# A change to a kernel

A Trainium2 kernel in raw Bass. Each change is traced through the code before it is run; then its result is given, and at the end why.

## The inputs

From the reference program:

~~~python
kernel_name = 'mk_xattn_ffn_d1_seqx_r4_51f25f'
~~~

The reference program's inputs, by name, type and shape:

~~~text
x: float32 [4, 512, 512]
itok_BxS_13_99985: int32 [4, 512]
ctx_2048: float32 [4, 512, 512]
L0_ffn_router_w: float32 [8, 512]
L0_ffn_wg: float32 [8, 512, 512]
L0_ffn_wu: float32 [8, 512, 512]
L0_ffn_wd: float32 [8, 512, 512]
~~~

## The kernel

This version passes the check below. Parts that the changes do not touch are left out, as marked.

~~~python
from contextlib import ExitStack
import concourse.bass as bass
from concourse import mybir
ALU = mybir.AluOpType
ACT = mybir.ActivationFunctionType
X = mybir.AxisListType.X
F32 = mybir.dt.float32
F32R = mybir.dt.float32r
BF16 = mybir.dt.bfloat16
F16 = mybir.dt.float16
I16 = mybir.dt.int16
I32 = mybir.dt.int32
U32 = mybir.dt.uint32
P = 128
N = 2048
D = 512
K = D // P
TILES = N // P
E1, E2 = 4, 8
B1 = TILES + E1 - 1
B2 = TILES + E2 - 1
MATS = 3 * E2
ID_STEP = 25000 // E1
EPS = 1e-5
QMAX = 127.0
CAP = N + P
FILLER_BLOCK = E2 * CAP
SCRATCH_ROWS = FILLER_BLOCK + P
ROW = D + 8
RSTD, INV, SCALE, NEG, TOKEN, CUBE = range(D, D + 6)
BEYOND = 1.0e9
EARLY, EARLY_AFTER = 5, 14
FULL = 9
RUNS = 2 * E2 + 1
DVE_COLS = 512
RING, ROWS = 4, 3
WARM_UP = (4, 5, 4)
TICKS, STEPS = B1 + 1, B2 + 5
SIZES = 3
GROUPS = [range(0, 3), range(3, EARLY), range(EARLY, FULL), range(9, 11), range(11, 15), range(15, 19), range(19, B2)]
EXTRA = (21, 22)
ORDER = [m for m in range(MATS) if m not in EXTRA]
ABOVE = 2
assert len(ORDER) == TICKS + ABOVE
SUM_PIECES = 4
# ... lines 46 to 51 stand in the diff
EXTRA_SCALES = {FIRST_PIECE[i] + SUM_PIECES + 1 + j: (i, j) for i in range(2) for j in range(SCALE_PIECES)}
EXTRA_CUT = {FIRST_PIECE[i] + SUM_PIECES + 1 + SCALE_PIECES: i for i in range(2)}
def moe_program(nc, x_in, tokens_in, ctx_in, router_in, weights_in, out):
    with ExitStack() as whole:
        stack = [whole]
        def sb(name, shape, dt):
            return stack[-1].enter_context(nc.sbuf_tensor(name, shape, dt))
        def sem(name):
            return whole.enter_context(nc.semaphore(name))
        x1_rows = nc.dram_tensor("x1_rows", [SCRATCH_ROWS, ROW], F32).ap()
        bank = [whole.enter_context(nc.psum_tensor(f"bank{i}", [P, D], F32)) for i in range(8)]
        ternary = sb("ternary", [P, MATS * K * D], BF16)
        staged = [sb(f"staged{i}", [P, K * D], F32) for i in range(2)]
        x = [sb(f"x{i}", [P, D], F32) for i in range(RING)]
        hT_hi = sb("hT_hi", [P, D], F32R)
        p = sb("p", [P, D], F32)
        pT_hi, pT_lo = sb("pT_hi", [P, D], F32R), sb("pT_lo", [P, D], F32R)
        row = [sb(f"row{i}", [P, ROW], F32) for i in range(ROWS)]
        squares = sb("squares", [P, D], F32)
        x1T = sb("x1T", [P, D], F32)
        filler = sb("filler", [P, ROW], F32)
        ident = sb("ident", [P, P], F32)
        ident16 = sb("ident16", [P, P], BF16)
        before = sb("before", [P, P], F32)
        before16 = sb("before16", [P, P], BF16)
        from16 = sb("from16", [P, P], BF16)
        ones = sb("ones", [P, P], F32)
        ones16 = sb("ones16", [P, P], BF16)
        iota_i = sb("iota_i", [P, P], I32)
        part_of_block = iota_i[:, :].bitcast(F32)
        iota = sb("iota", [P, P], F32)
        iota16 = sb("iota16", [P, P], F16)
        half_powers = sb("half_powers", [P, 2], F32)
        minus_one = sb("minus_one", [P, B2], F32)
        token1 = sb("token1", [P, TILES], F32)
        token1_i = sb("token1_i", [P, TILES], I32)
        token_ids = sb("token_ids", [P, TILES], I32)
        at_least = sb("at_least", [P, (E1 + 1) * TILES], F32)
        member = sb("member", [P, E1 * TILES], F32)
        scan = sb("scan", [P, E1 * TILES], F32)
        earlier = sb("earlier", [P, E1 * TILES], F32)
        placed = sb("placed", [P, E1 * TILES], F32)
# ... lines 94 to 96 left out
        small = sb("small", [P, 7, E1], F32)
        started1 = sb("started1", [P, B1 * (E1 - 1)], F32)
# ... lines 99 to 147 left out
        with ExitStack() as inner:
            stack.append(inner)
            h = sb("h", [P, D], F32)
            hT_lo = sb("hT_lo", [P, D], F32R)
            ctx_hi = sb("ctx_hi", [P, E1 * K * D], F32R)
            ctx_lo = sb("ctx_lo", [P, E1 * K * D], F32R)
# ... lines 154 to 161 left out
        def spare(matrix, n, dt):
            first = matrix * K * D
            return ternary[:, first:first + n].bitcast(dt)
        row_hot = spare(12, TILES * P, F16).rearrange("p (t r) -> p t r", t=TILES)
        block_hot = spare(13, TILES * B1, F16).rearrange("p (t b) -> p t b", t=TILES)
        ones_wide = spare(14, 2 * E1 * TILES, F32)
        ctx_raw = [spare(16 + 2 * e, 2 * K * D, F32) for e in range(E1)]
# ... lines 169 to 172 left out
        extra = ctx_raw[E1 - 1]
        def cols_of(slots, col, n=1):
            if slots[0] < EARLY:
                tile, first = staged[slots[0] // 3], slots[0] % 3
            else:
                tile, first = late_rows, slots[0] - EARLY
            if len(slots) == 1:
                return tile[:, first * ROW + col:first * ROW + col + n]
            three = tile[:, first * ROW:(first + len(slots)) * ROW].rearrange("p (s c) -> p s c", c=ROW)
            return three[:, :, col:col + n]
        hT_ps, pT_ps, x1T_ps, y_ps = bank[0], bank[1], bank[2], bank[3]
        a_ps = [bank[4], bank[5]]
# ... lines 185 to 195 left out
        ctx_in_sem = [sem(f"ctx_in{e}") for e in range(E1)]
        ctx_hi_ready, ctx_lo_ready = sem("ctx_hi_ready"), sem("ctx_lo_ready")
# ... lines 198 to 206 left out
        abs_ready, mean_ready, w_mean_ready, w_scale_ready = (
            sem(n) for n in ("abs_ready", "mean_ready", "w_mean_ready", "w_scale_ready"))
# ... lines 209 to 215 left out
        h_ready, hT_ready, hT_hi_ready, hT_lo_ready = (sem(n) for n in ("h_ready", "hT_ready", "hT_hi_ready", "hT_lo_ready"))
        a_ready, sil_ready, p_ready = (sem(n) for n in ("a_ready", "sil_ready", "p_ready"))
# ... lines 218 to 222 left out
        ranked, index_ready, counted, counts_read = (sem(n) for n in ("ranked", "index_ready", "counted", "counts_read"))
        store_at_ready = sem("store_at_ready")
        row_out = [sem(f"row_out{i}") for i in range(ROWS)]
        filler_out, bound_ready, filled = sem("filler_out"), sem("bound_ready"), sem("filled")
        slots_ready, experts2_ready, blocks_ready = (sem(n) for n in ("slots_ready", "experts2_ready", "blocks_ready"))
        spread_ready, by_slot_ready = sem("spread_ready"), sem("by_slot_ready")
        x1_in = [sem(f"x1_in{s}") for s in range(B2)]
        sizes = sem("sizes")
        t8_ready, tT_ready, qT_ready = (sem(n) for n in ("t8_ready", "tT_ready", "qT_ready"))
        g_ready, u_ready, relu_ready, relu2_ready = (sem(n) for n in ("g_ready", "u_ready", "relu_ready", "relu2_ready"))
        prod_ready, amax_ready, inv_ready, r_scale_ready, out_scale_ready = (
            sem(n) for n in ("prod_ready", "amax_ready", "inv_ready", "r_scale_ready", "out_scale_ready"))
        r8_ready, rT_ps_ready, rT_ready = (sem(n) for n in ("r8_ready", "rT_ps_ready", "rT_ready"))
        d_ready, out_ready, out_done = sem("d_ready"), sem("out_ready"), sem("out_done")
        POOL_TILES = 3
        def landed(b):
            return 16 * (b // ROWS + 1)
        def group_of(s):
            return next(i for i, slots in enumerate(GROUPS) if s in slots)
        block = whole.enter_context(nc.Block())
        @block.sync
        def _(sp):
            sp.dma_start(token_ids[:, :], tokens_in).then_inc(token_in, 16)
            sp.dma_start(router[:, :], router_in).then_inc(router_landed, 16)
            def load_context(e):
                sp.dma_start(ctx_raw[e], ctx_in[e]).then_inc(ctx_in_sem[e], 16)
            def load_weights(i):
                if i in (2, 3):
                    sp.dma_start(staged_of(i), weights_in[ORDER[i]]).then_inc(staged_early_in[i - 2], 16)
                    return
                if i >= 4:
                    last = i - 4 if i < 6 else i - 2
                    sp.wait_ge(dve_part, last + 1)
                    sp.wait_ge(act_part, last + 1)
                sp.dma_start(staged_of(i), weights_in[ORDER[i]]).then_inc(staged_in[i % 2], 16)
            load_context(0)
            load_weights(0)
# ... lines 260 to 275 stand in the diff
                    sp.wait_ge(extra_part, SCALE_PIECES)
                    sp.dma_start(extra, weights_in[EXTRA[1]]).then_inc(extra_in, 16)
            def load(s):
                first = sp.value_load(base[s >= EARLY][s:s + 1, 0:1], min_val=0, max_val=SCRATCH_ROWS - P)
                sp.dma_start(cols_of([s], 0, ROW), x1_rows[bass.ds(first, P)]).then_inc(x1_in[s], 16)
            sp.wait_ge(slots_ready, 1)
            for b in range(EARLY_AFTER - ROWS + 1, EARLY_AFTER + 1):
                sp.wait_ge(row_out[b % ROWS], landed(b))
            for s in range(EARLY):
                if s % 3 == 0:
                    sp.wait_ge(dve_part, len(ORDER) - 1 + s // 3)
                    sp.wait_ge(act_part, len(ORDER) - 1 + s // 3)
                load(s)
            def fill(e):
                last = sp.value_load(bound[0:1, e:e + 1], min_val=0, max_val=FILLER_BLOCK - P)
                sp.dma_start(x1_rows[bass.ds(last, P)], filler[:, :]).then_inc(filled, 16)
            sp.wait_ge(bound_ready, 1)
            for e in range(E2 // 2):
                fill(e)
            sp.wait_ge(slots_ready, 2)
            for b in range(B1 - ROWS, B1):
                sp.wait_ge(row_out[b % ROWS], landed(b))
            sp.wait_ge(y_ready, B1)
            for s in range(EARLY, FULL):
                load(s)
            for e in range(E2 // 2, E2):
                fill(e)
            sp.wait_ge(filled, E2 * 16)
            sp.wait_ge(filler_out, 16)
            for s in range(FULL, B2):
                load(s)
        @block.gpsimd
        def _(pool):
            pool.iota(iota_i[:, :], [[1, P]], base=0, channel_multiplier=0).then_inc(made, 1)
            pool.iota(token1_i[:, :], [[P, TILES]], base=1, channel_multiplier=1).then_inc(made, 1)
# ... lines 311 to 350 left out
            def gather(b):
                if not 0 <= b < B1:
                    return
                if b >= RING:
                    pool.wait_ge(x1_ready, b - RING + 1)
                pool.indirect_dma_start(x[b % RING][:, :], None, x_in,
                                        bass.IndirectOffsetOnAxis(ap=gather1[:, b:b + 1], axis=0),
                                        bounds_check=N - 1, oob_is_err=False).then_inc(x_in_sem[b % RING], 16)
# ... lines 359 to 361 left out
            def inverse_deviation(b):
                if not 0 <= b < B1:
                    return
                if b >= 2:
                    pool.wait_ge(p_ready, b - 1)
                pool.wait_ge(var_ready, b + 1)
                pool.tensor_tensor(rstd1[b % 2][:, :], var_eps[b % 2][:, :], half_powers[:, 0:1], ALU.pow)\
                    .then_inc(rstd1_ready, 1)
# ... lines 370 to 373 left out
                pool.wait_ge(squares_ready, b + 1)
                pool.tensor_scalar(s[:, 2:3], s[:, 1:2], 1e-10 / D, 1e-10 * EPS, ALU.mult, ALU.add).then_inc(norm2, 1)
                pool.tensor_copy(r[:, TOKEN:TOKEN + 1].bitcast(I32), gather1[:, b:b + 1]).then_inc(norm2, 1)
                pool.wait_ge(norm2, 7 * b + 1)
                pool.wait_ge(largest_ready, b + 1)
                pool.tensor_tensor(r[:, RSTD:INV + 1], s[:, 2:4], half_powers[:, :], ALU.pow).then_inc(norm2, 1)
                pool.wait_ge(norm2, 7 * b + 3)
                pool.tensor_scalar(r[:, SCALE:SCALE + 1], r[:, INV:INV + 1], r[:, RSTD:RSTD + 1], QMAX,
                                   ALU.min, ALU.mult).then_inc(norm2, 1)
                pool.tensor_scalar(s[:, 4:5], r[:, INV:INV + 1], s[:, 3:4], r[:, RSTD:RSTD + 1],
                                   ALU.mult, ALU.mult).then_inc(norm2, 1)
                pool.wait_ge(norm2, 7 * b + 5)
                pool.tensor_scalar(s[:, 4:5], s[:, 4:5], 1.0, 1.0 / QMAX, ALU.max, ALU.mult).then_inc(norm2, 1)
                pool.wait_ge(norm2, 7 * b + 6)
                pool.tensor_scalar(r[:, CUBE:CUBE + 1], s[:, 4:5], s[:, 4:5], s[:, 4:5],
                                   ALU.mult, ALU.mult).then_inc(norm2, 1)
            def place(b):
                if not 0 <= b < B1:
                    return
                if b >= ROWS:
                    pool.wait_ge(row_out[b % ROWS], landed(b - ROWS))
                pool.wait_ge(index_ready, b + 1)
                pool.tensor_scalar(store_at[b % ROWS][:, :], index_f[b % 2][:, :], pad1[:, b:b + 1], None, ALU.add)\
                    .then_inc(store_at_ready, 1)
            def store(b):
                if not 0 <= b < B1:
                    return
                pool.wait_ge(store_at_ready, b + 1)
                pool.wait_ge(norm2, 7 * b + 7)
                pool.indirect_dma_start(x1_rows, bass.IndirectOffsetOnAxis(ap=store_at[b % ROWS][:, :], axis=0),
                                        row[b % ROWS][:, :], None, bounds_check=SCRATCH_ROWS - 1, oob_is_err=False)\
                    .then_inc(row_out[b % ROWS], 16)
            pool.wait_ge(sorted1, 1)
            gather(0)
# ... lines 408 to 418 stand in the diff
                if t + 2 >= RING:
                    gather(t + 2)
                quantising(t - 2)
                place(t - 3)
                store(t - 3)
                inverse_deviation(t + 2)
            def factors_of(group):
                slots = list(GROUPS[group])
                few = slice(slots[0], slots[-1] + 1)
                late = slots[0] >= EARLY
                first, n = (EARLY, B2 - EARLY) if late else (0, EARLY)
                gu, gud = (by_slot[late][:, i * n + slots[0] - first:i * n + slots[-1] + 1 - first, None] for i in (0, 1))
                for s in slots:
                    pool.wait_ge(x1_in[s], 16)
                pool.wait_ge(by_slot_ready, late + 1)
                pool.tensor_tensor(cap_scale[:, few, None], cols_of(slots, CUBE), gu, ALU.mult).then_inc(sizes, 1)
                pool.tensor_tensor(down_size[:, few, None], cols_of(slots, CUBE), gud, ALU.mult).then_inc(sizes, 1)
                pool.wait_ge(sizes, SIZES * group + 1)
                pool.tensor_tensor(least_max[:, few], cap_scale[:, few], minus_one[:, few], ALU.pow).then_inc(sizes, 1)
            def output_scale(b):
                pool.wait_ge(sizes, SIZES * (group_of(b) + 1))
                pool.wait_ge(amax_ready, b + 1)
                pool.tensor_scalar(out_scale[:, b:b + 1], fac[b % 2][:, 0:1], least_max[:, b:b + 1],
                                   down_size[:, b:b + 1], ALU.max, ALU.mult).then_inc(out_scale_ready, 1)
            def scatter(b):
                pool.wait_ge(out_ready, b + 1)
                pool.indirect_dma_start(out, bass.IndirectOffsetOnAxis(ap=cols_of([b], TOKEN).bitcast(I32), axis=0),
                                        cols_of([b], 0, D), None, bounds_check=N - 1, oob_is_err=False)\
                    .then_inc(out_done, 16)
            place(B1 - 2)
            factors_of(0)
            quantising(B1 - 1)
            place(B1 - 1)
            store(B1 - 2)
# ... lines 453 to 463 left out
        def _(act):
            act.preload_act_table(ACT.Silu)
            def high_halves(e):
                act.wait_ge(ctx_in_sem[e], 16)
                nc.scalar.activation(ctx_hi[:, e * K * D:(e + 1) * K * D], ctx_raw[e], ACT.Copy)\
                    .then_inc(ctx_hi_ready, 1)
            def sum_abs(i):
                if i >= len(ORDER):
                    return
                m = ORDER[i]
                if m > EXTRA[1]:
                    act.wait_ge(extra_part, SCALE_PIECES * len(EXTRA))
                if i in (2, 3):
                    act.wait_ge(staged_early_in[i - 2], 16)
                else:
                    act.wait_ge(staged_in[i % 2], 16 * (i // 2 + (i < 2)))
                nc.scalar.activation(ternary[:, m * K * D:(m + 1) * K * D], staged_of(i), ACT.Abs,
                                     accum_out=abs_sum[:, 2 * i:2 * i + 1]).then_inc(abs_ready, 1)
            def scale_part(i):
                m = ORDER[i]
                act.wait_ge(w_scale_ready, i + 1)
                nc.scalar.activation(ternary[:, m * K * D + DVE_COLS:(m + 1) * K * D].bitcast(I16),
                                     staged_of(i)[:, DVE_COLS:], ACT.Copy, scale=w_scale[:, m:m + 1])\
                    .then_inc(act_part, 1)
# ... lines 488 to 495 left out
            def scale_piece(x, j):
                m, first, end = EXTRA[x], EXTRA_CUTS[j], EXTRA_CUTS[j + 1]
# ... lines 498 to 502 left out
                nc.scalar.activation(ternary[:, m * K * D + first:m * K * D + end].bitcast(I16),
                                     extra[:, first:end], ACT.Copy, scale=w_scale[:, m:m + 1])\
# ... lines 505 to 519 left out
            def silu(b):
                if not 0 <= b < B1:
                    return
                act.wait_ge(a_ready, b + 1)
# ... lines 524 to 526 left out
                nc.scalar.activation(p[:, :], a_ps[b % 2][:, :], ACT.Silu, scale=rstd1[b % 2][:, :])\
# ... lines 528 to 535 left out
            def evict_hT(b):
# ... lines 537 to 539 left out
                if b >= 1:
                    act.wait_ge(a_ready, b)
                nc.scalar.activation(hT_hi[:, :], hT_ps[:, :], ACT.Copy).then_inc(hT_hi_ready, 1)
            def evict_tT(b):
# ... lines 544 to 548 left out
                else:
                    act.wait_ge(a_ready, B1)
                nc.scalar.activation(qT[b % 2][:, :], tT_ps.bitcast(I16), ACT.Copy).then_inc(qT_ready, 1)
            def relu_square(b):
                if not 0 <= b < B2:
                    return
                act.wait_ge(g_ready, b + 1)
                if b >= 1:
                    act.wait_ge(relu2_ready, b)
                nc.scalar.activation(relu[:, :], g_ps[b % 2][:, :], ACT.Relu).then_inc(relu_ready, 1)
                act.wait_ge(relu_ready, b + 1)
                if b >= 1:
                    act.wait_ge(prod_ready, b)
                nc.scalar.activation(relu2[:, :], relu[:, :], ACT.Square).then_inc(relu2_ready, 1)
            def evict_rT(b):
                if not 0 <= b < B2:
                    return
                act.wait_ge(rT_ps_ready, b + 1)
                if b >= 2:
                    act.wait_ge(d_ready, b - 1)
                nc.scalar.activation(rT[b % 2][:, :], rT_ps.bitcast(I16), ACT.Copy).then_inc(rT_ready, 1)
            def copy_by_slot(late):
                act.wait_ge(blocks_ready, late + 1)
                nc.scalar.activation(by_slot[late][:, :], by_slot_ps[late], ACT.Copy).then_inc(by_slot_ready, 1)
            def quantise_prod(b):
                if not 0 <= b < B2:
                    return
                act.wait_ge(r_scale_ready, b + 1)
                if b >= 1:
                    act.wait_ge(rT_ps_ready, b)
                nc.scalar.activation(r8[:, :], prod[b % 2][:, :], ACT.Copy, scale=fac[b % 2][:, 2:3])\
                    .then_inc(r8_ready, 1)
            high_halves(0)
            sum_abs(0)
            high_halves(1)
            sum_abs(1)
# ... lines 585 to 609 stand in the diff
                sum_abs(t + 1 + ABOVE)
                if t in EXTRA_SUMS:
                    sum_piece(*EXTRA_SUMS[t])
            evict_tT(0)
            square(B1 - 1)
            evict_x1T(B1 - 1)
            evict_tT(1)
            copy_by_slot(0)
            relu_square(0)
            evict_tT(2)
            relu_square(1)
            quantise_prod(0)
            evict_tT(3)
            for u in range(2, STEPS):
                relu_square(u)
                if u > 2:
                    evict_tT(u + 1)
                if u == 3:
                    copy_by_slot(1)
                evict_rT(u - 2)
                quantise_prod(u - 1)
        @block.vector
        def _(dve):
            chain = sem("chain")
            count = [0]
            def link(ins):
                count[0] += 1
                ins.then_inc(chain, 1)
                dve.wait_ge(chain, count[0])
            dve.wait_ge(made, 2)
            dve.tensor_copy(iota[:, :], iota_i[:, :])
            dve.tensor_copy(iota16[:, :], iota_i[:, :]).then_inc(iota_read, 1)
            dve.tensor_copy(token1[:, :], token1_i[:, :])
            dve.memset(at_least[:, 0:TILES], 1.0)
            dve.memset(at_least[:, E1 * TILES:], 0.0)
            dve.wait_ge(token_in, 16)
            for e in range(1, E1):
# ... lines 647 to 649 left out
            link(dve.tensor_tensor(member[:, :], at_least[:, 0:E1 * TILES], at_least[:, TILES:], ALU.subtract))
            m3 = member[:, :].rearrange("p (e t) -> p e t", e=E1)
            blocks, blocks_sum, excess, excess_sum, start, lift, per_expert = (small[:, i, :] for i in range(7))
            blocks = blocks.bitcast(I32)
            count_ps = bank[7][:, 256:256 + E1]
# ... lines 655 to 671 left out
            link(dve.tensor_tensor_scan(excess_sum, ones[:, 0:E1], excess, 0.0, ALU.mult, ALU.add))
            link(dve.tensor_tensor(lift, excess_sum, excess, ALU.subtract))
            wide = [P, E1, TILES]
            rank3 = bank[7][:, 0:E1 * TILES].rearrange("p (e t) -> p e t", e=E1)
            placed3 = placed[:, :].rearrange("p (e t) -> p e t", e=E1)
# ... lines 677 to 679 left out
            link(dve.tensor_reduce(place[:, :], placed[:, :].rearrange("p (e t) -> p t e", e=E1), X, ALU.add))
# ... lines 681 to 690 left out
            link(dve.tensor_tensor_scan(blocks_sum, ones[:, 0:E1], blocks, 0.0, ALU.mult, ALU.add))
# ... lines 692 to 695 left out
            wide = [P, B1, E1 - 1]
# ... lines 697 to 711 left out
            def low_half(e, part):
                first = part * K * D // 2
                cols = slice(e * K * D + first, e * K * D + first + K * D // 2)
                if part == 0:
                    dve.wait_ge(*((ctx_hi_ready, e + 1) if e < 2 else (pool_hi_ready, e - 1)))
                ins = dve.tensor_tensor(ctx_lo[:, cols], ctx_raw[e][:, first:first + K * D // 2],
                                        ctx_hi[:, cols].bitcast(F32), ALU.subtract)
                if part == 1:
                    ins.then_inc(ctx_lo_ready, 1)
            def mean_of(i):
                m = ORDER[i]
                dve.wait_ge(mean_ready, i + 1)
                dve.tensor_scalar(w_mean[:, m:m + 1], mean_ps[:, 64 + 2 * i:65 + 2 * i], 1.0 / (D * D), EPS,
                                  ALU.mult, ALU.max).then_inc(w_mean_ready, 1)
            def scale_of(i):
                m = ORDER[i]
                dve.wait_ge(w_mean_ready, i + 1)
                dve.reciprocal(w_scale[:, m:m + 1], w_mean[:, m:m + 1]).then_inc(w_scale_ready, 1)
            def scale_part(i):
                m = ORDER[i]
                dve.wait_ge(w_scale_ready, i + 1)
                dve.tensor_scalar(ternary[:, m * K * D:m * K * D + DVE_COLS].bitcast(I16),
                                  staged_of(i)[:, 0:DVE_COLS], w_scale[:, m:m + 1], None, ALU.mult)\
                    .then_inc(dve_part, 1)
# ... lines 736 to 739 left out
            def cut(i):
                dve.wait_ge(dve_part, i + 1)
                dve.wait_ge(act_part, i + 1)
                limit(ORDER[i])
# ... lines 744 to 782 left out
            def hT_rest(b):
                if not 0 <= b < B1:
                    return
                dve.wait_ge(hT_hi_ready, b + 1)
                dve.tensor_tensor(hT_lo[:, :], hT_ps[:, :], hT_hi[:, :].bitcast(F32), ALU.subtract)\
                    .then_inc(hT_lo_ready, 1)
            def gate(b):
# ... lines 790 to 792 left out
                dve.scalar_tensor_tensor(p[:, :], a_ps[b % 2][:, :], rstd1[b % 2][:, :], p[:, :],
# ... lines 794 to 855 left out
            def slot_tables(late, runs, reached, first, delta):
                one, pick = in_run[late], picked[late]
                after_links()
                next_link(dve.tensor_scalar(reached[:, 0:runs], first[:, 0:runs], token1[:, 0:1], None, ALU.is_lt))
# ... lines 860 to 963 left out
                if not 0 <= b < B2:
                    return
                dve.wait_ge(prod_ready, b + 1)
                if b >= 2:
                    dve.wait_ge(out_scale_ready, b - 1)
                f = fac[b % 2]
                dve.tensor_reduce(f[:, 0:1], prod[b % 2][:, :], X, ALU.max,
                                  apply_absolute_value=True).then_inc(amax_ready, 1)
            def product_scale(b):
                if not 0 <= b < B2:
                    return
                f = fac[b % 2]
                dve.wait_ge(amax_ready, b + 1)
                dve.reciprocal(f[:, 1:2], f[:, 0:1]).then_inc(inv_ready, 1)
                dve.wait_ge(sizes, SIZES * (group_of(b) + 1))
                dve.wait_ge(inv_ready, b + 1)
                dve.tensor_scalar(f[:, 2:3], f[:, 1:2], cap_scale[:, b:b + 1], QMAX, ALU.min, ALU.mult)\
                    .then_inc(r_scale_ready, 1)
            def output(b):
                if not 0 <= b < B2:
                    return
                dve.wait_ge(d_ready, b + 1)
                dve.wait_ge(out_scale_ready, b + 1)
                dve.scalar_tensor_tensor(cols_of([b], 0, D), down_bank(b)[:, :], out_scale[:, b:b + 1],
                                         cols_of([b], 0, D), ALU.mult, ALU.add).then_inc(out_ready, 1)
            dve.wait_ge(gathering, 1)
            mean_of(0)
            scale_of(0)
            low_half(0, 0)
            moments_of(0)
            aggregate(0)
            normalise(0)
            variance(0)
            mean_of(1)
# ... lines 998 to 1044 stand in the diff
                next(interlude, None)
                one_hot(t - 3)
                next(interlude, None)
# ... lines 1048 to 1062 stand in the diff
                row_index(t - 3)
                next(interlude, None)
                moments_of(t + 2)
                next(interlude, None)
                hT_rest(t + 1)
# ... lines 1068 to 1085 stand in the diff
            top_logits(B1 - 2)
            choice(B1 - 2)
            one_hot(B1 - 2)
            largest(B1 - 1)
            row_index(B1 - 2)
            top_logits(B1 - 1)
            choice(B1 - 1)
            one_hot(B1 - 1)
            quantise(2)
            product_of(0)
            row_index(B1 - 1)
            largest_product(0)
            product_scale(0)
            quantise(3)
            late = late_slots()
            next(late)
            product_of(1)
            for u in range(2, STEPS):
                next(late, None)
                next(late, None)
                if u > 2:
                    quantise(u + 1)
                next(late, None)
                next(late, None)
                largest_product(u - 1)
                next(late, None)
                product_scale(u - 1)
                next(late, None)
                next(late, None)
                output(u - 4)
                product_of(u)
        @block.tensor
        def _(pe):
            pe.wait_ge(made, 6)
            pe.wait_ge(sorting, 1)
            width = E1 * TILES
            pe.matmul(bank[7][:, 0:width], before[:, :], member[:, :], start=True, stop=False)
            pe.matmul(bank[7][:, 0:width], ones[:, :], earlier[:, :], start=False, stop=True)
            pe.wait_ge(part_made, 1)
            pe.matmul(bank[7][:, 256:256 + E1], part_of_block, small[:, 6, :], start=True,
                      stop=True).then_inc(sort_pe, 1)
            pe.wait_ge(router_sum_ready, 1)
            pe.matmul(router_ps, ones[:, :], router_sum[:, :], start=True, stop=True).then_inc(router_mean_ready, 1)
            pe.wait_ge(blocks_hot_ready, 1)
            for i in range(TILES - POOL_TILES):
                if i == TILES - POOL_TILES - 1:
                    for t in range(POOL_TILES):
                        pe.wait_ge(pool_hot_ready, t + 1)
                        pe.matmul(bank[6][:, 0:B1], row_hot[:, t, :], block_hot[:, t, :], start=False, stop=False)
                pe.wait_ge(hot_ready, i + 1)
                last = pe.matmul(bank[6][:, 0:B1], row_hot[:, POOL_TILES + i, :], block_hot[:, POOL_TILES + i, :],
                                 start=(i == 0), stop=(i == TILES - POOL_TILES - 1))
            last.then_inc(sort_pe, 1)
            pe.wait_ge(table_read, 1)
            pe.wait_ge(consts_ready, 1)
            pe.matmul(counts_ps, ones16[:, :], ebase16[:, :], start=True, stop=True)
            def transpose1(ps, src):
# ... lines 1143 to 1155 stand in the diff
                                         start=(n == 0 and k == 0), stop=(n == 2 and k == K - 1))
                return last
            expert_of = {}
            def load_expert(b):
                if 0 <= b < B1:
                    expert_of[b] = pe.value_load(expert1[0:1, b:b + 1], min_val=0, max_val=E1 - 1)
            def sum_mean(i):
                t = i - ABOVE
                n = 2 if t in EXTRA_MEAN else 1
                pe.wait_ge(abs_ready, i + 1)
                if n == 2:
                    pe.wait_ge(extra_total_ready, EXTRA_MEAN[t] + 1)
                if i >= 1:
                    pe.wait_ge(w_mean_ready, i)
                pe.matmul(mean_ps[:, 64 + 2 * i:64 + 2 * i + n], ones[:, :], abs_sum[:, 2 * i:2 * i + n],
                          start=False, stop=True, skip_group_check=True).then_inc(mean_ready, 1)
            def transpose_h(b):
                if not 0 <= b < B1:
                    return
                pe.wait_ge(h_ready, b + 1)
                if b >= 1:
                    pe.wait_ge(hT_lo_ready, b)
                transpose1(hT_ps, h).then_inc(hT_ready, 1)
# ... lines 1179 to 1197 stand in the diff
                pe.wait_ge(p_ready, b + 1)
                if b >= 1:
                    pe.wait_ge(pT_lo_ready, b)
                transpose1(pT_ps, p).then_inc(pT_ready, 1)
            def second_product(b):
                if not 0 <= b < B1:
                    return
                pe.wait_ge(pT_lo_ready, b + 1)
                if b >= 1:
                    pe.wait_ge(x1_ready, b)
                product1(y_ps, pT_hi, pT_lo, expert_of[b]).then_inc(y_ready, 1)
            def transpose_x1(b):
                if not 0 <= b < B1:
                    return
                pe.wait_ge(x1_ready, b + 1)
                if b >= 1:
                    pe.wait_ge(x1T_copied, b)
                transpose1(x1T_ps, row[b % ROWS]).then_inc(x1T_ready, 1)
            def logits(b):
                if not 0 <= b < B1:
                    return
                pe.wait_ge(x1T_copied, b + 1)
                if b >= 1:
                    pe.wait_ge(choice_ready, b)
                for k in range(K):
                    last = pe.matmul(logits_ps[:, 0:E2], x1T[:, k * P:(k + 1) * P],
                                     router[:, k * E2:(k + 1) * E2], start=(k == 0), stop=(k == K - 1))
                last.then_inc(logits_ready, 1)
            def rank(b):
                if not 0 <= b < B1:
                    return
                pe.wait_ge(onehot_ready, b + 1)
                if b > EARLY_AFTER:
                    pe.wait_ge(counts_read, 1)
                pe.matmul(counts_ps, before16[:, :], onehot[b % 2][:, :], start=False, stop=True,
# ... lines 1233 to 1239 left out
            def transpose2(ps, src):
                for k in range(K):
                    last = pe.transpose(ps[:, k * P:(k + 1) * P], src[:, k * P:(k + 1) * P].bitcast(BF16),
                                        ident16[:, :])
                return last
            def product2(ps, left, e, kind):
                for k in range(K):
                    last = pe.matmul(ps[:, :], left[:, k * P:(k + 1) * P],
# ... lines 1248 to 1265 left out
            def transpose_q(b):
# ... lines 1267 to 1271 left out
                else:
                    pe.wait_ge(hT_lo_ready, B1)
# ... lines 1274 to 1297 left out
                if not 0 <= b < B2:
                    return
                pe.wait_ge(r8_ready, b + 1)
                if b >= 1:
                    pe.wait_ge(rT_ready, b)
                else:
                    pe.wait_ge(choice_ready, B1)
                transpose2(rT_ps, r8).then_inc(rT_ps_ready, 1)
            def down_product(b):
                if not 0 <= b < B2:
                    return
                pe.wait_ge(rT_ready, b + 1)
                if b == 0:
                    pe.wait_ge(p_ready, B1 - 1)
                elif b == 1:
                    pe.wait_ge(by_slot_ready, 2)
                elif b < B2 - 2:
                    pe.wait_ge(out_ready, b - 1)
                elif b == B2 - 2:
                    pe.wait_ge(prod_ready, B2 - 1)
                else:
                    pe.wait_ge(relu_ready, B2 - 1)
                product2(down_bank(b), rT[b % 2], ffn_expert[b], 2).then_inc(d_ready, 1)
            def warm_up(n):
                for _ in range(n):
                    pe.matmul(bank[3][:, :], iota16[:, :], iota16[:, None, :].to_broadcast([P, K, P]),
                              start=True, stop=True)
            sum_mean(0)
            pe.wait_ge(experts1_ready, 1)
            load_expert(0)
            warm_up(WARM_UP[0])
            sum_mean(1)
            warm_up(WARM_UP[1])
            transpose_h(0)
            warm_up(WARM_UP[2])
# ... lines 1333 to 1357 stand in the diff
                logits(t - 2)
                count_in(t - 3)
            transpose_x1(B1 - 1)
            gate_product(0)
            rank(B1 - 2)
            transpose_q(1)
            spread_means(0)
            logits(B1 - 1)
            count_in(B1 - 2)
            up_product(0)
            load_ffn_expert(1)
            rank(B1 - 1)
            gate_product(1)
            transpose_q(2)
            count_in(B1 - 1)
            up_product(1)
            load_ffn_expert(2)
            gate_product(2)
            transpose_q(3)
            up_product(2)
            load_ffn_expert(3)
            transpose_r(0)
            for u in range(3, B2):
                gate_product(u)
                up_product(u)
                load_ffn_expert(u + 1)
                transpose_q(u + 1)
                if u == 3:
                    spread_means(1)
                transpose_r(u - 2)
                down_product(u - 3)
            transpose_r(B2 - 2)
            down_product(B2 - 3)
            down_product(B2 - 2)
            transpose_r(B2 - 1)
            down_product(B2 - 1)
def kernel(x, itok_BxS_13_99985, ctx_2048, L0_ffn_router_w, L0_ffn_wg, L0_ffn_wu, L0_ffn_wd):
    import numpy as np
    import concourse.bacc as bacc
    from concourse.bass_utils import run_bass_kernel_spmd
# ... lines 1398 to 1416 left out
~~~

## The check

Each version is built for the chip and then run in the instruction-level simulator with its race detector on. The run must end, and the outputs must be finite and agree with the reference within bounds. A version can fail by a data race, a semaphore race, a deadlock, NaN or inf, wrong values, a read of memory that it has not written, or a refusal by the build. The simulator fills memory that was never written with NaN and refuses most reads of bytes that still belong to an earlier tile. The race detector takes semaphore waits and drains, with what follows from them, as order. Queue order serves between TensorE's matmuls and transposes, except in the row-tile case below; on another engine it does not order a compute instruction's write after an earlier compute instruction's read, whatever the distance. It also counts as data races, when nothing orders them, two engines on one PSUM bank and 32-partition quadrant, reads included; two matmuls from different row tiles of one tiling mode into one bank and quadrant; and two Pool instructions in which different Q7 cores both read or both write the same 16 partitions, the cores being counted from each operand's start partition. A wait on an engine's compute instruction covers its earlier compute instructions. Most reads of SBUF or PSUM bytes last written under another tensor's name are refused, padding included.

## Change 1, to the kernel above

~~~diff
--- before.py
+++ after.py
@@ -46,6 +46,7 @@
 EXTRA_CUTS = (0, 704, 1376, 2048)
 SCALE_PIECES = len(EXTRA_CUTS) - 1
 FIRST_PIECE = (3, 11)
+SETTLED = 8
 EXTRA_SUMS = {FIRST_PIECE[i] + j: (i, j) for i in range(2) for j in range(SUM_PIECES)}
 EXTRA_TOTAL = {FIRST_PIECE[i] + SUM_PIECES: i for i in range(2)}
 EXTRA_MEAN = {FIRST_PIECE[i] + SUM_PIECES + 1: i for i in range(2)}
@@ -260,16 +261,16 @@
             load_context(1)
             load_weights(1)
             sp.wait_ge(gathering, 2)
+            load_context(2)
             load_weights(2)
-            load_context(2)
             load_weights(3)
             load_context(3)
             for i in range(4, len(ORDER)):
                 load_weights(i)
-                if i == 4:
+                if i == 5:
                     sp.wait_ge(made, 12)
                     sp.dma_start(x1_rows[FILLER_BLOCK:SCRATCH_ROWS], filler[:, :]).then_inc(filler_out, 16)
-                if i == FIRST_PIECE[0] + ABOVE:
+                if i == FIRST_PIECE[0] + ABOVE + 1:
                     sp.wait_ge(ctx_lo_ready, E1)
                     sp.dma_start(extra, weights_in[EXTRA[0]]).then_inc(extra_in, 16)
                 if i == FIRST_PIECE[1] + ABOVE + 1:
@@ -408,11 +409,11 @@
             pool.memset(fence[:, :1], 0.0).then_inc(gathering, 1)
             gather(1)
             pool.memset(fence[:, 1:2], 0.0).then_inc(gathering, 1)
+            gather(2)
             inverse_deviation(0)
+            gather(3)
+            inverse_deviation(1)
             high_halves(2)
-            gather(2)
-            inverse_deviation(1)
-            gather(3)
             high_halves(3)
             pool.wait_ge(tables1_ready, 1)
             for t in range(TICKS):
@@ -585,25 +586,27 @@
             scale_part(0)
             evict_hT(0)
             scale_part(1)
-            sum_abs(2)
             silu(0)
             evict_hT(1)
-            scale_part(2)
             evict_pT(0)
-            sum_abs(3)
+            sum_abs(2)
             silu(1)
             evict_hT(2)
-            scale_part(3)
-            sum_abs(4)
+            scale_part(2)
+            sum_abs(3)
             for t in range(2, TICKS):
                 evict_pT(t - 1)
+                if t == 2:
+                    sum_abs(2 + ABOVE)
                 square(t - 2)
-                if t > 2:
+                if t >= SETTLED:
                     scale_part(t + ABOVE)
                 silu(t)
                 evict_x1T(t - 2)
                 evict_hT(t + 1)
                 if t == 2:
+                    scale_part(3)
+                if t < SETTLED:
                     scale_part(t + ABOVE)
                 if t in EXTRA_SCALES:
                     scale_piece(*EXTRA_SCALES[t])
@@ -998,47 +1001,44 @@
             scale_of(1)
             low_half(0, 1)
             hT_rest(0)
+            low_half(1, 0)
             moments_of(1)
             aggregate(1)
             normalise(1)
             variance(1)
             scale_part(0)
-            scale_part(1)
             gate(0)
             hT_rest(1)
-            mean_of(2)
-            scale_of(2)
-            low_half(1, 0)
+            low_half(1, 1)
+            scale_part(1)
             pT_rest(0)
             moments_of(2)
             aggregate(2)
             normalise(2)
             variance(2)
-            low_half(1, 1)
+            mean_of(2)
+            scale_of(2)
+            low_half(2, 0)
             gate(1)
+            hT_rest(2)
+            low_half(2, 1)
             scale_part(2)
-            mean_of(3)
-            scale_of(3)
-            hT_rest(2)
             moments_of(3)
             aggregate(3)
             variance(3)
-            scale_part(3)
-            low_half(2, 0)
-            low_half(2, 1)
             early, factors = early_slots(), mean_products()
             for t in range(2, TICKS):
                 interlude = {EARLY_AFTER + 4: early, B1: factors}.get(t, iter(()))
                 residual(t - 2)
                 top_logits(t - 3)
                 negative_mean(t - 2)
-                if t > 2:
+                if t >= SETTLED:
                     mean_of(t + ABOVE)
                 if t in EXTRA_MEAN:
                     extra_mean(EXTRA_MEAN[t], t + ABOVE)
                 next(interlude, None)
                 choice(t - 3)
-                if t > 2:
+                if t >= SETTLED:
                     scale_of(t + ABOVE)
                 if t in EXTRA_MEAN:
                     extra_scale(EXTRA_MEAN[t])
@@ -1048,15 +1048,18 @@
                 pT_rest(t - 1)
                 next(interlude, None)
                 normalise(t + 1)
+                if t == 2:
+                    mean_of(3)
+                    scale_of(3)
                 next(interlude, None)
                 if t == B1:
                     quantise(0)
                 largest(t - 2)
                 next(interlude, None)
                 if t == 2:
-                    mean_of(t + ABOVE)
-                    scale_of(t + ABOVE)
-                scale_part(t + ABOVE)
+                    scale_part(3)
+                elif t >= SETTLED:
+                    scale_part(t + ABOVE)
                 next(interlude, None)
                 gate(t)
                 next(interlude, None)
@@ -1068,18 +1071,27 @@
                 next(interlude, None)
                 aggregate(t + 2)
                 variance(t + 2)
+                if t < SETTLED:
+                    mean_of(t + ABOVE)
+                    scale_of(t + ABOVE)
+                    scale_part(t + ABOVE)
                 for _ in interlude:
                     pass
                 if t == 2:
                     low_half(3, 0)
                     low_half(3, 1)
-                if 5 <= t < 9:
+                if 5 <= t < 8:
                     cut(t - 5)
+                if t == 9:
+                    cut(3)
                 if t in EXTRA_TOTAL:
                     extra_total(EXTRA_TOTAL[t], t + 1 + ABOVE)
                 if t in EXTRA_CUT:
                     extra_cut(EXTRA_CUT[t])
-                cut(t + ABOVE)
+                if 2 < t <= SETTLED:
+                    cut(t + ABOVE - 1)
+                if t >= SETTLED:
+                    cut(t + ABOVE)
             residual(B1 - 1)
             negative_mean(B1 - 1)
             quantise(1)
@@ -1143,13 +1155,15 @@
                 for k in range(K):
                     last = pe.transpose(ps[:, k * P:(k + 1) * P], src[:, k * P:(k + 1) * P], ident[:, :])
                 return last
-            def product1(ps, hi, lo, e, first=False):
+            def product1(ps, hi, lo, e, b=None):
                 pairs = [(hi, ctx_hi), (hi, ctx_lo), (lo, ctx_hi)]
                 for n, (left, right) in enumerate(pairs):
-                    if first and n == 1:
+                    if n == 1 and b == 0:
                         pe.wait_ge(ctx_lo_ready, 1)
-                    if first and n == 2:
-                        pe.wait_ge(hT_lo_ready, 1)
+                    if n == 1 and b == 1:
+                        pe.wait_ge(ctx_lo_ready, e + 1)
+                    if n == 2 and b in (0, 1):
+                        pe.wait_ge(hT_lo_ready, b + 1)
                     for k in range(K):
                         last = pe.matmul(ps[:, :], left[:, k * P:(k + 1) * P],
                                          right[:, bass.ds(e * (K * D) + k * D, D)],
@@ -1179,19 +1193,18 @@
             def first_product(b):
                 if not 0 <= b < B1:
                     return
-                if b == 0:
-                    pe.wait_ge(hT_hi_ready, 1)
-                    pe.wait_ge(ctx_hi_ready, 1)
+                if b < 2:
+                    pe.wait_ge(hT_hi_ready, b + 1)
+                    pe.wait_ge(ctx_hi_ready, b + 1)
                     pe.wait_ge(centred, 1)
                 else:
                     pe.wait_ge(hT_lo_ready, b + 1)
-                if b >= 2:
                     pe.wait_ge(p_ready, b - 1)
-                if 1 <= b < E1:
+                if 2 <= b < E1:
                     pe.wait_ge(ctx_lo_ready, expert_of[b] + 1)
                 if b == E1:
                     pe.wait_ge(ctx_lo_ready, E1)
-                product1(a_ps[b % 2], hT_hi, hT_lo, expert_of[b], b == 0).then_inc(a_ready, 1)
+                product1(a_ps[b % 2], hT_hi, hT_lo, expert_of[b], b).then_inc(a_ready, 1)
             def transpose_p(b):
                 if not 0 <= b < B1:
                     return
@@ -1333,25 +1346,26 @@
             first_product(0)
             load_expert(1)
             transpose_h(1)
-            sum_mean(2)
             transpose_p(0)
             first_product(1)
             load_expert(2)
             transpose_h(2)
-            sum_mean(3)
+            sum_mean(2)
             second_product(0)
             for t in range(2, TICKS):
                 transpose_p(t - 1)
-                if t > 2:
+                if t >= SETTLED:
                     sum_mean(t + ABOVE)
                 first_product(t)
                 load_expert(t + 1)
                 if t == 2:
-                    sum_mean(t + ABOVE)
+                    sum_mean(3)
                 rank(t - 3)
                 transpose_x1(t - 2)
                 transpose_h(t + 1)
                 second_product(t - 1)
+                if t < SETTLED:
+                    sum_mean(t + ABOVE)
                 if t == B1:
                     transpose_q(0)
                     load_ffn_expert(0)
~~~

### Trace

1. The diff, in order.
- `SETTLED = 8` is a new constant.
- SP: `load_context(2)` moves before `load_weights(2)`. The filler DMA moves to i == 5 and the load of `EXTRA[0]` to i == 6.
- Pool: `gather(2)` and `gather(3)` come earlier, and `high_halves(2)` comes later.
- ACT: `sum_abs(2..4)`, `scale_part(2)`, `scale_part(3)` and `scale_part(5..9)` move later, using `staged`, `abs_ready` and `act_part`.
- DVE: `low_half` and `scale_part` are reordered. `mean_of`/`scale_of`/`scale_part` of 3..9 move to after `gate` or to the tick's end, and the cuts are redistributed.
- PE `product1`/`first_product`: waits for b = 1 on `ctx_lo_ready` and `hT_lo_ready` move inside the product.
- PE `sum_mean(2..9)` moves. For 2 <= t < 8 it now stands after `second_product(t - 1)`. It touches `mean_ps` and `mean_ready`.

2. SP. Loads 4 and 5 wait for parts >= 1 and 2; load 6 waits for 5. Scale parts still run 0, 1, 2, 3, 4 on both engines, with part 4 at tick 2. `extra` is issued after load 6 and `ctx_lo_ready` 4, which `low_half(3, 1)` gives at tick 2. The first `sum_piece` comes at t = 3 and needs nothing later. `made` 12 does not depend on the loads. No cycle here.

3. Pool. `gather(2)` and `gather(3)` have b < RING, so they carry no wait, and they fill `x[2]` and `x[3]` for the first time. `inverse_deviation(1)` waits for `var_ready` 2. DVE's `variance(1)` precedes `low_half(2, 0)`, which waits for `pool_hi_ready` 1. So `high_halves(2)` after it blocks nobody in a ring.

4. Does `first_product(1)` read halves not yet written? Its first four matmuls wait for `hT_hi_ready` 2 and `ctx_hi_ready` 2. The second four wait for `ctx_lo_ready` e + 1, and the last four for `hT_lo_ready` 2. Those cover the reads for experts 0 and 1; the lines that build the table are left out. `evict_hT(2)` still waits for `a_ready` 2, and `hT_rest(2)` follows it through `hT_hi_ready` 3. On DVE, `hT_rest(1)` and `low_half(1, 1)` precede `gate(1)`, so there is no deadlock. Closed by `pe.wait_ge(hT_lo_ready, b + 1)`.

5. Cuts. t = 3..8 cut 4..9, and t = 8..19 cut 10..21. t = 5, 6, 7 cut 0, 1, 2, and t = 9 cuts 3. Every index 0..21 occurs once. Each cut waits for both part counts at i + 1, and ACT reaches `scale_part(t + 1)` in tick t - 1. At t = 8, `EXTRA_MEAN` agrees with the early branch on PE and DVE alike. The counts hold.

6. `sum_mean` writes `mean_ps` on PE and `mean_of` reads it on DVE. Which bank is that? The assignment is left out, but the printed lines narrow it. Banks 0 to 5 are `hT_ps`, `pT_ps`, `x1T_ps`, `y_ps` and `a_ps`, all rewritten whole by transposes or products. That leaves 6 and 7 for `mean_ps`, `logits_ps` and `counts_ps`.
 `logits` uses start=True for each block, while `counts_ps` accumulates over all blocks with start=False. The Trainium skill's PSUM page says a first matmul clears the written bits of the whole bank in its quadrants, so logits and counts cannot share a bank. `mean_ps` therefore lies with one of them.

7. Is it the logits bank? In the version before, at t > 2, `sum_mean(t + 2)` follows `transpose_p(t - 1)`, whose `p_ready` t comes from `gate(t - 1)` on DVE in tick t - 1. `top_logits(t - 3)` is on DVE in tick t, and nothing would order PE's mean write after that read. The passing version would have collided. So the mean columns, which start at 64, lie in the counts bank.

8. The old order in that bank, at t > 2: PE issues `count_in(t - 4)`, `sum_mean(t + 2)`, `rank(t - 3)`. DVE runs `mean_of(t + 2)`, then `one_hot(t - 3)`, then `row_index(t - 3)`. `rank` waits for `onehot_ready`, given after the mean read. `sum_mean` stands after the previous block's `count_in` and before the next `rank`, when no rank read is pending. At t = 2, where the mean was late, `rank(-1)` and `count_in(-1)` are empty. This agrees with step 7.

9. New order at t = 3. PE issues `transpose_p(2)`, `first_product(3)`, `rank(0)`, `transpose_x1(1)`, `transpose_h(4)`, `second_product(2)`, `sum_mean(5)`, `logits(1)`, `count_in(0)`. DVE runs `one_hot(0)`, `pT_rest(2)`, `normalise(4)`, `largest(1)`, `gate(3)`, `row_index(0)`, `moments_of(5)`, `hT_rest(4)`, `mean_of(5)`.
 `row_index(0)` is where block 0's rank turns into an index; its body is left out, but it must take the rank from `counts_ps` before `count_in(0)` changes it. Is `sum_mean(5)` ordered after that read?

10. Its waits, one by one.
- `abs_ready` 6 is from `sum_abs(5)`, on ACT at the end of tick 2.
- `w_mean_ready` 5 is from `mean_of(4)`, on DVE at the end of tick 2.
- Of the PE waits in front of it, `pT_lo_ready` 3 is from `pT_rest(2)`, `h_ready` 5 from `normalise(4)`, and `x1_ready` 2 from `residual(1)`, which runs earlier still.
All precede `gate(3)` and `row_index(0)` on DVE. Nothing makes PE wait for `row_index(0)`.

11. So PE's write to the mean columns and DVE's read of the counts stand unordered, in one bank and all quadrants. The PSUM page says such accesses collide even at disjoint columns, and the check counts them as a race. The reverse side is open too: the printed order shows no wait from `mean_of(5)` back to `count_in(0)`, since `row_index(0)` precedes `mean_of(5)`. The pattern repeats at t = 4, 5, 6 and 7. At t = 8 the early branch restores the old shape.

12. Weighing. The SP, Pool and ACT moves, the cuts and the split waits of `first_product(1)` hold. No wait cycle was found, and the values would probably come out right if timing allowed. The finding is the late `sum_mean` of ticks 3 to 7 beside `row_index` and `count_in` in the counts bank. The bank is inferred rather than printed, which leaves some doubt. The forecast is a PSUM bank race, reported first.

Verdict before the run: it fails with a data race (chance of passing: 21 in 100).

### Result

The version failed with a data race.

~~~text
PsumBankConflict: PSUM bank conflict (core 0): PE WRITE(bank6) and the earlier DVE READ(bank6) both use PSUM bank 6, partitions 0-31, and nothing orders them: the earlier instruction is DVE instruction #118 and engine PE is only synchronized with DVE instructions through #115.
Prior Instruction I-2345 : DVE TensorScalarPtr wait:S[ranked]>=1 out=[dt.float32@picked_rank_set:[[8, 128], [1, 8]], dt.float32@index_f0_set:[[1, 128], [1, 1]]] in=[dt.float32@bank6_set:[[512, 128], [1, 8]], 1, dt.bfloat16@onehot0_set:[[8, 128], [1, 8]]] op0=AluOpType.mult reverse0=False op1=AluOpType.mult reverse1=False apply_transpose=False is_tensor_scalar_addr=False is_scalar_tensor_tensor=True is_tensor_tensor_scan=False negate_second_output=False  update:S[index_ready]++1
Current Instruction I-3968 :  PE Matmult wait:S[w_mean_ready]>=5 out=[dt.float32@bank6_set+74:[[512, 128], [1, 1]]] in=[dt.float32@abs_sum_set+10:[[44, 128], [1, 1]], dt.float32@ones_set:[[128, 128], [1, 128]]] start_tensor_calc=False stop_tensor_calc=True tile_size=(128, 128) tile_position=(0, 0)  update:S[mean_ready]++1
~~~

## Trying a fix

Steps 9 to 11 found this fault. The write at `bank6_set+74` is column 64 + 2 * 5, so `sum_mean(5)` at t = 3; its `w_mean_ready` wait of 5 and the other PE waits reach DVE only through #115, while `row_index(0)` is #118. Issuing it after `count_in(t - 3)` closes both sides.

~~~diff
--- before.py
+++ after.py
@@ -1365,6 +1365,4 @@
                 transpose_h(t + 1)
                 second_product(t - 1)
-                if t < SETTLED:
-                    sum_mean(t + ABOVE)
                 if t == B1:
                     transpose_q(0)
@@ -1372,4 +1370,6 @@
                 logits(t - 2)
                 count_in(t - 3)
+                if t < SETTLED:
+                    sum_mean(t + ABOVE)
             transpose_x1(B1 - 1)
             gate_product(0)
~~~

`count_in(t - 3)` likely waits for `index_ready`, since it also writes the counts bank after `row_index(t - 3)`; the mean then inherits that order. The next `rank` waits for a `one_hot` that follows `mean_of`, so the read is covered too. `logits(t - 2)` needs `evict_x1T(t - 2)` and `choice(t - 3)`, both ahead of the scale work, so no ring forms. The main risk is a hidden fault in the moved staging or halves. Chance of passing: 77 in 100.

The patched version passed the check.

The pass bears out the order in `bank6` in the simulator; it was not run on a chip. The patch cures the fault and keeps the change's other moves. It gives up issuing `sum_mean` ahead of `logits` and `count_in` in ticks 2 to 7; in tick 2, where `count_in(-1)` is empty, only `logits(0)` comes in between. That `count_in` awaits `index_ready` remains a guess at a left-out line; the pass shows only that some wait ahead of the moved write gives the order.

## Why change 1 failed

The deciding rule, from the Trainium skill's PSUM page and the check, is one bank and one quadrant for one engine at a time, whatever the columns. Before the change, at t > 2, each `sum_mean(t + ABOVE)` stood behind the previous tick's `count_in` and ahead of `rank(t - 3)`, so no rank was waiting to be read. By that page a chip collision raises an error and corrupts reads: harm where the two overlap.

The trace in hindsight. The forecast was right, and steps 10 and 11 decided it. Step 1 is wrong for index 3: in tick 2 its `mean_of`, `scale_of` and `scale_part` on DVE stand ahead of `gate(2)`, which does not touch the cause. Steps 6 and 7 inferred the shared bank because the assignment of `mean_ps` is left out; the message confirms it as `bank6`. Step 9 guessed that `row_index(0)` reads the ranks there; the message shows that too. The reverse race of step 11, `count_in(0)` against the read in `mean_of(5)`, is not shown by the message; the patched version closes it, since `mean_of(5)` waits for a `sum_mean(5)` issued after `count_in(0)`. Step 12's remark that values would probably come out right was not tested on the failing version.

To carry over. When a matmul that shares a PSUM bank and quadrant with another engine's accesses is moved along the PE queue, check which wait now orders it with each of them, and which orders PE's next write there after the moved result's own reader; disjoint columns do not help.
